# Four-level stack of attention, feed-forward and mixture-of-experts layers

A Trainium2 kernel in raw Bass, and a series of changes to it. Each change is traced through the code, then its result is given.

The kernel keeps the token state `X` in SBUF as 16 pairs of 128 rows and runs nine sublayers over it: attention, feed-forward and a mixture of experts. Each sublayer first works in four groups, where the vector engine and Pool normalise, the tensor engine transposes and projects through `PS`, and the scalar engine copies results back to SBUF. The five attention sublayers then call `pipelined`, in which the vector, scalar, tensor and Pool engines each run their own list of steps, each step lagging the turn by a fixed number of pairs, with two slots chosen by `par`. All engines run their own streams, and counting semaphores such as `sc_ps`, `pt_sb`, `ct_sb`, `o_ps` and `x_ready` order every transfer between them. The eight `PS` banks are shared by many steps, so the waits must keep engines apart by bank as well as by column.

## The inputs

The reference program's inputs, by name, type and shape:

~~~text
x: float32 [32, 64, 128]
ctx_1024: float32 [32, 64, 128]
mask_BxS2_ik0: int32 [32, 64]
mask_Bx1xSxS2_if1: int32 [32, 1, 64, 64]
mask_BxS2_bk0: bool [32, 64]
L0_xattn_WQ: float32 [128, 128]
L0_xattn_WK: float32 [128, 128]
L0_xattn_WV: float32 [128, 128]
L0_xattn_WO: float32 [128, 128]
L0_ffn_U1: float32 [128, 32]
L0_ffn_V1: float32 [32, 512]
L0_ffn_b1: float32 [512]
L0_ffn_U2: float32 [512, 32]
L0_ffn_V2: float32 [32, 128]
L0_ffn_b2: float32 [128]
L1_xattn_Wq: float32 [128, 128]
L1_xattn_bq: float32 [128]
L1_xattn_Aq: float32 [128, 16]
L1_xattn_Bq: float32 [16, 128]
L1_xattn_Wk: float32 [128, 128]
L1_xattn_bk: float32 [128]
L1_xattn_Ak: float32 [128, 16]
L1_xattn_Bk: float32 [16, 128]
L1_xattn_Wv: float32 [128, 128]
L1_xattn_bv: float32 [128]
L1_xattn_Av: float32 [128, 16]
L1_xattn_Bv: float32 [16, 128]
L1_xattn_Wo: float32 [128, 128]
L1_xattn_bo: float32 [128]
L1_xattn_Ao: float32 [128, 16]
L1_xattn_Bo: float32 [16, 128]
L1_ffn_W1: float32 [512, 128]
L1_ffn_b1: float32 [512]
L1_ffn_W2: float32 [128, 512]
L1_ffn_b2: float32 [128]
L1_ffn_scale: float32 []
L2_xattn_Wv: float32 [8, 8]
L2_xattn_Wk: float32 [8, 8]
L2_xattn_Wq: float32 [8, 8]
L2_xattn_Wo: float32 [128, 128]
L2_xattn_bo: float32 [128]
L2_ffn_n1_w: float32 [128]
L2_ffn_n2_w: float32 [128]
L2_ffn_wq: float32 [128, 128]
L2_ffn_wk: float32 [128, 128]
L2_ffn_wv: float32 [128, 128]
L2_ffn_wo: float32 [128, 128]
L2_ffn_qn_w: float32 [8]
L2_ffn_kn_w: float32 [8]
L2_ffn_gate_w: float32 [4, 128]
L2_ffn_e0_up: float32 [256, 128]
L2_ffn_e0_down: float32 [128, 256]
L2_ffn_e1_w1: float32 [256, 128]
L2_ffn_e1_w2: float32 [256, 128]
L2_ffn_e1_down: float32 [128, 256]
L2_ffn_e2_l1: float32 [256, 128]
L2_ffn_e2_l2: float32 [256, 256]
L2_ffn_e2_l3: float32 [256, 256]
L2_ffn_e2_l4: float32 [128, 256]
L2_ffn_e3_down: float32 [128, 128]
L2_ffn_e3_up: float32 [256, 128]
L2_ffn_e3_out: float32 [128, 256]
L3_xattn_ln_x_g: float32 [128]
L3_xattn_ln_x_b: float32 [128]
L3_xattn_ln_l_g: float32 [128]
L3_xattn_ln_l_b: float32 [128]
L3_xattn_q_gamma: float32 [64]
L3_xattn_k_gamma: float32 [64]
L3_xattn_W_q: float32 [128, 128]
L3_xattn_W_kv: float32 [128, 256]
L3_xattn_W_out: float32 [128, 128]
L3_xattn_b_out: float32 [128]
L3_ffn_Wg: float32 [8, 128, 512]
L3_ffn_Wu: float32 [8, 128, 512]
L3_ffn_Wd: float32 [8, 512, 128]
~~~

## The kernel

This version passes the check below. Parts that the changes do not touch are left out, as marked.

~~~python
from contextlib import ExitStack
import concourse.bass as bass
from concourse import mybir
P = 128
B, S, D = 32, 64, 128
NPAIR = B * S // P
NG = 4
PPG = NPAIR // NG
BPG = B // NG
GT = PPG * P
F32 = mybir.dt.float32
BF16 = mybir.dt.bfloat16
ALU = mybir.AluOpType
ACT = mybir.ActivationFunctionType
AX = mybir.AxisListType.X
LN_EPS, RMS_EPS, RMS3_EPS = 1e-5, 1.1920929e-07, 1e-8
FLT_MAX = 3.4028234e38
L0A, L0F, L1A, L1F, L2A, L2F, L2M, L3A, L3F = range(9)
ATT = {L0A: 0, L1A: 1, L2A: 2, L2F: 3, L3A: 4}
NORMS = [1, 1, 1, 1, 1, 2, 1, 3, 1]
TURNS = [1, 1, 1, 1, 1, 1, 1, 2, 1]
def before(counts, k):
    return NG * sum(counts[:k])
X_UPS = [NPAIR if k in ATT else NG for k in range(9)]
def x_after(k):
    return sum(X_UPS[:k + 1])
PACK = [("L0_WQ", 128), ("L0_WK", 128), ("L0_WV", 128), ("L0_WO", 128),
# ... lines 28 to 40 left out
OFF = {}
# ... lines 42 to 45 left out
NPACK = _at
MOE_CHUNKS = [("e2_l1", 0, 0), ("e2_l1", 1, 1), ("e3_down", 0, 2), ("e0_up", 0, 8), ("e0_up", 1, 9),
# ... lines 48 to 50 left out
MOE_IN = {"e2_l2": ([0, 1], 1), "e2_l3": ([6, 7], 6), "e3_up": ([2], 2)}
MOE_OUTS = [(6, 0, "e0_down", (8, 9), 4), (12, 3, "e3_out", (10, 11), 8),
            (14, 2, "e2_l4", (0, 1), 10), (14, 1, "e1_down", (4, 5), 13)]
NCH = len(MOE_CHUNKS)
def acts_through(n):
    return sum(dst is not None for _, _, dst in MOE_CHUNKS[:n + 1])
NACT = acts_through(NCH - 1)
H_PS = {L0F: 0, L1F: NG * 6, L2M: NG * 10, L3F: NG * (10 + NCH)}
H_SB = {L0F: 0, L1F: NG * 6, L2M: NG * 10, L3F: NG * (10 + NACT)}
H_MUL = {L2M: 0, L3F: NG * 2}
NCHUNK3 = 32
def groups(eng, body):
    body(0)
    with eng.Fori(1, NG) as g:
        body(g)
def wait(eng, sem, value):
    if isinstance(value, int) and value <= 0:
        return
    eng.wait_ge(sem, value)
def pipelined(eng, steps, unit=2):
    lo = min(lag for lag, _ in steps)
    hi = max(lag for lag, _ in steps)
    first = hi + hi % 2 + 2
    last = NPAIR + min(lo, 0)
    last -= (last - first) % 2
    def turn(t, static):
        for lag, step in steps:
            p = t - lag
            if static and not 0 <= p < NPAIR:
                continue
            step(p, None)
    for t in range(lo, first):
        turn(t, True)
    with eng.Fori(0, (last - first) // 2) as j:
        for half in range(2):
            for lag, step in steps:
                step(2 * j + (first + half - lag), (first + half - lag) % 2)
    for t in range(last, NPAIR + hi):
        turn(t, True)
def build_program(nc, x, ctx_tok, ctx_T2, mask_q, mask_qk, mask_key, pack, rows, lora_A, lora_B,
                  gate_up, down, out):
    es = ExitStack()
    with es:
        def sb(name, shape, dt=F32):
            return es.enter_context(nc.sbuf_tensor(name, shape, dt))
        def sem(name):
            return es.enter_context(nc.semaphore(name))
        X = sb("X", [P, NPAIR, D])
        Zr = sb("Zr", [P, NPAIR, D])
        CTX = Zr
        arena = sb("arena", [P, 12 * GT])
        W = sb("W", [P, NPACK])
        ROWS = sb("ROWS", [1, 3 * D])
        WGU = sb("WGU", [P, 8, 2, 512])
        WD = sb("WD", [P, 8, 4, D])
        QT = sb("QT", [P, NPAIR, P])
        KT = sb("KT", [P, B, P])
        KT64 = KT[:, 0:B // 2, :].rearrange("p a (b k) -> p (a b) k", k=S)
        V = sb("V", [P, B, D])
        ctx2 = sb("ctx2", [P, BPG, 2, S])
        yT2 = CL = ctx2
        LA = arena[0:16, 0:512].rearrange("p (n d) -> p n d", n=4)
        LB = arena[0:16, 512:1024].rearrange("p (n d) -> p n d", n=4)
        Kx = arena[:, 0:4096].rearrange("p (r b c) -> p r b c", r=2, b=2)
        Qs = sb("Qs", [P, 2, P])
        PR = arena[:, 4096:6144].rearrange("p (r c) -> p r c", r=2)
        arena2 = sb("arena2", [P, 4 * GT])
        PT = arena2[:, :].rearrange("p (r n q) -> p r n q", r=2, n=8)
# ... lines 119 to 131 left out
        yT = arena2[:, 2 * GT:3 * GT]
        Hs = arena[:, :].rearrange("p (n t) -> p n t", n=12)
        oT = arena2[:, 3 * GT:4 * GT]
        sq = arena[:, 2048:3584]
        ss = sb("ss", [P, 128])
        rs = sb("rs", [P, 128])
        qkn = arena[:, 0:1536]
        oddT = sb("oddT", [P, 2, BPG, 4])
        Er = sb("Er", [32, 4, D])
        E2 = sb("E2", [P, 4, 32])
        XO = sb("XO", [32, BPG, S])
        GM = sb("GM", [P, BPG, S])
        lg = sb("lg", [P, PPG, 4])
# ... lines 145 to 179 left out
        BD = sb("BD", [P, 3, 16, 8])
        PS = es.enter_context(nc.psum_tensor("PS", [P, 8, 512], F32))
        PSf = PS[:, :, :].rearrange("p a b -> p (a b)")
        def w(name, i=None, n=128, rows_=P):
            o, size = OFF[name]
            if i is None:
                return W[0:rows_, o:o + size]
            return W[0:rows_, o + i * n:o + (i + 1) * n]
        def col(name, i=0):
            o = OFF[name][0] + i
            return W[:, o:o + 1]
# ... lines 191 to 200 left out
            sem("a_" + n) for n in ("pt_ps", "pt_sb", "vz", "pv", "ct", "o", "kd"))
        h_ps, h_sb, h_mul, acc_ps, o_sb, ot_ps = (sem("f_" + n) for n in ("h_ps", "h_sb", "h_mul", "acc", "o_sb", "ot"))
        e_ps, e_sb, odd_sb, xo_ps, xo_sb, g_ps, g_sb = (
            sem("l_" + n) for n in ("e_ps", "e_sb", "odd", "xo_ps", "xo_sb", "g_ps", "g_sb"))
        lg_ps, gate_v, gate_e, wt_sb, oe_ps, derived = (
            sem("m_" + n) for n in ("lg", "gate_v", "gate_e", "wt", "oe", "derived"))
        sums_sb, n_gate, w_done, moe_sb, x_part, d_ps, n_ms, n_kp = (
            sem(n) for n in ("r_sums", "m_gate2", "m_w", "m_sum", "m_x", "f_down", "n_ms", "n_kp"))
        SMALL = 16 * 6
        TOK = [L0A, L1A, L2A]
        block = es.enter_context(nc.Block())
        @block.sync
        def _(sp):
            sp.dma_start(X[:, :, :], x).then_inc(dma_x, 16)
# ... lines 215 to 217 left out
            for a in range(3):
                with sp.Fori(int(a == 0), NG) as g:
                    sp.wait_ge(kv_ps, NG * a + g)
                    sp.dma_start(ctx2[:, :, :, :], ctx_T2[:, g, :, :, :]).then_inc(dma_ctx2, 16)
            sp.wait_ge(x_ready, x_after(L2M))
            sp.dma_start(CTX[:, :, :], ctx_tok).then_inc(dma_ctx, 16)
            sp.wait_ge(x_ready, x_after(L3F))
            sp.dma_start(out, X[:, :, :]).then_inc(dma_out, 16)
            sp.wait_ge(dma_out, 16)
        @block.gpsimd
        def _(pool):
            pool.memset(zero[:, :], 0.0).then_inc(consts, 1)
            pool.memset(ones_row[:, :], 1.0).then_inc(consts, 1)
            pool.memset(mhalf[:, :], -0.5).then_inc(consts, 1)
            pool.memset(eps_c[:, 0:1], LN_EPS).then_inc(consts, 1)
            pool.memset(eps_c[:, 1:2], RMS_EPS).then_inc(consts, 1)
            pool.memset(eps_c[:, 2:3], 0.0).then_inc(consts, 1)
            pool.memset(causalf[:, :], 0.0).then_inc(consts, 1)
            pool.memset(Vz[:, :, :, :], 0.0).then_inc(consts, 1)
            pool.wait_ge(consts, 8)
            def pick(o, src, pattern, base, cm, op=ALU.not_equal, fill=1.0):
                pool.affine_select(out=o, in_=src, compare_op=op, fill=fill, base=base, pattern=pattern,
                                   channel_multiplier=cm).then_inc(consts, 1)
            pick(ident[:, :], zero[:, 0:P], [[-1, P]], 0, 1)
            pick(hm16a[:, :], mhalf[:, 0:16], [[-8, 16]], 0, 1, ALU.is_ge, 0.0)
# ... lines 243 to 246 left out
            pick(Sel2[:, :, :, :].rearrange("p j c (b r) -> p j c b r", b=8),
                 zero[:, 0:512].rearrange("p (j c b r) -> p j c b r", j=4, c=4, b=8),
                 [[128, 4], [0, 4], [-64, 8], [-2, 4]], -9, 1)
            pool.wait_ge(consts, 14)
            pick(hm16[:, :], hm16a[:, :], [[8, 16]], 7, -1, ALU.is_ge, 0.0)
            pick(mB[:, :, :], mB[:, :, :], [[32, 4], [4, 8]], 3, -1, ALU.is_ge, 0.0)
            pick(hm2[:, :], mhalf[:, 0:2], [[-64, 2]], 0, 1, ALU.is_ge, 0.0)
            pick(low4[:, :, :], zero[:, 0:16].rearrange("p (e j) -> p e j", e=4), [[-1, 4], [1, 4]], 0, 0, ALU.is_ge, 1.0)
            pool.wait_ge(consts, 18)
            pick(hm2[:, :], hm2[:, :], [[64, 2]], 63, -1, ALU.is_ge, 0.0)
            pool.wait_ge(consts, 19)
            pick(sel2f[:, :, :], zero[0:2, 0:P].rearrange("p (b q) -> p b q", b=2), [[-1, 2], [0, S]], 0, 1)
            pool.wait_ge(consts, 20)
            pick(causalf[0:64, :], causalf[0:64, :], [[-1, S]], 0, 1, ALU.is_ge, -1e9)
            pool.wait_ge(consts, 21)
            pick(causalf[64:128, :], causalf[64:128, :], [[-1, S]], 0, 1, ALU.is_ge, -1e9)
            def rstd_of(v, eps, ms=None, kp=None):
                pool.wait_ge(n_aggr, v)
                var, mu = mv[:, :, 1], mv[:, :, 0]
                if ms is not None:
                    pool.tensor_tensor(rstd[:, :], mu, mu, ALU.mult).then_inc(n_ms, 1)
                    pool.wait_ge(n_ms, 2 * ms + 1)
                    pool.tensor_tensor(rstd[:, :], var, rstd[:, :], ALU.add).then_inc(n_ms, 1)
                    pool.wait_ge(n_ms, 2 * ms + 2)
                    var = rstd[:, :]
                pool.tensor_tensor(ve[:, :], var, eps_c[:, eps:eps + 1].to_broadcast([P, PPG]), ALU.add).then_inc(n_ve, 1)
                pool.wait_ge(n_ve, v)
                if kp is None:
                    pool.tensor_tensor(rstd[:, :], ve[:, :], mhalf[:, 0:PPG], ALU.pow).then_inc(n_rstd, 1)
                else:
                    pool.tensor_tensor(ve[:, :], ve[:, :], mhalf[:, 0:PPG], ALU.pow).then_inc(n_kp, 1)
                    pool.wait_ge(n_kp, v)
                    pool.tensor_tensor(rstd[:, :], ve[:, :], kp, ALU.mult).then_inc(n_rstd, 1)
            def norms(k, g, t=0):
                return before(NORMS, k) + NORMS[k] * g + t + 1
            def pairs(a, nh, nk):
                hm = hm16 if nh == 16 else hm2
                nc_ = nh * nk
                kt = KT64 if nk == S else KT[:, :, :]
                def spread(p, par):
                    par = p % 2 if par is None else par
                    wait(pool, sc_ps, NPAIR * a + p - 1)
                    pool.tensor_tensor(Kx[:, par, 1, 0:nc_].rearrange("p (h k) -> p h k", h=nh),
                                       kt[:, 2 * p + 1, :].unsqueeze(1).to_broadcast([P, nh, nk]),
                                       hm[:, :].unsqueeze(2).to_broadcast([P, nh, nk]),
                                       ALU.mult).then_inc(kx_p, 1)
                def normalise(p, par):
                    par = p % 2 if par is None else par
                    pool.wait_ge(rc_sb, NPAIR * a + p + 1)
                    pr = PR[:, par, 0:nc_].rearrange("p (h k) -> p h k", h=nh)
                    pool.tensor_tensor(pr, pr, rc[:, par, 0:nh].unsqueeze(2).to_broadcast([P, nh, nk]),
                                       ALU.mult).then_inc(pn_sb, 1)
                pool.wait_ge(k_sb, NG * (a + 1))
                pipelined(pool, [(-2, spread), (0, normalise)])
            pool.wait_ge(consts_v, 1)
            def group_norms(k, g):
                if k == L0A:
                    rstd_of(norms(k, g), 0, kp=keep[:, :].rearrange("p (g j) -> p g j", j=PPG)[:, g, :])
                elif k == L2M:
                    rstd_of(norms(k, g), 1, ms=NG + g)
                else:
                    rstd_of(norms(k, g), 0)
                if k == L2F:
                    pool.wait_ge(n_done, norms(k, g))
                    pool.tensor_copy(Zr[:, :, :].rearrange("p (g j) d -> p g j d", j=PPG)[:, g], y[:, :, :])\
                        .then_inc(z_copied, 1)
                    rstd_of(norms(k, g, 1), 1, ms=g)
                if k == L3A:
                    rstd_of(norms(k, g, 1), 0)
                    rstd_of(norms(k, g, 2), 0)
                if k in (L2F, L3A):
                    u = NG * (k == L3A) + g
                    n = 128 if k == L2F else 24
                    pool.wait_ge(ss_sb, u + 1)
                    pool.tensor_tensor(rs[:, 0:n], ss[:, 0:n], mhalf[:, 0:n], ALU.pow).then_inc(rs_sb, 1)
            for k in range(9):
                groups(pool, lambda g, k=k: group_norms(k, g))
                if k in ATT:
                    pairs(ATT[k], *((2, 128) if k == L3A else (16, 64)))
        @block.scalar
        def _(act):
# ... lines 328 to 334 left out
            act.dma_start(WD[:, :, :, :], down).then_inc(dma_moe, 16)
            act.wait_ge(consts_v, 1)
            def turned(k, g, t=0):
                return before(TURNS, k) + TURNS[k] * g + t + 1
            def turn_out(k, g, t, outs, scale=None, bias=None):
                act.wait_ge(t_ps, turned(k, g, t))
                for n, o in enumerate(outs):
                    src = PS[:, 7, :]
                    if len(o.shape) == 3:
                        src = src.rearrange("p (b s) -> p b s", s=S)
                    if scale is None:
                        ins = act.activation(o, src, ACT.Copy)
                    else:
                        ins = act.activation(o, src, ACT.Identity, bias=bias if bias is not None else 0.0, scale=scale)
                ins.then_inc(t_sb, 1)
            def pairs(k):
                a = ATT[k]
                L3 = k == L3A
                nc_ = 256 if L3 else 1024
                scale = {L0A: 8 ** -0.5, L1A: 8 ** -0.5, L2A: 128 ** -0.5, L2F: 8 ** -0.5, L3A: 64 ** -0.5}[k]
                def exps(p, par):
                    par = p % 2 if par is None else par
                    act.wait_ge(sub_sb, NPAIR * a + p + 1)
                    act.activation(PR[:, par, 0:nc_], PR[:, par, 0:nc_], ACT.Exp, scale=scale).then_inc(exp_sb, 1)
                def query(p, par):
                    par = p % 2 if par is None else par
                    wait(act, sc_ps, NPAIR * a + p - 1)
                    act.activation(Qs[:, par, :], QT[:, p, :], ACT.Copy).then_inc(qs_sb, 1)
                def values(p, par):
                    par = p % 2 if par is None else par
                    wait(act, pv_ps, NPAIR * a + p - 1)
                    if L3:
                        ins = act.activation(Vz[:, par, :, 0:P], V3p(p), ACT.Copy)
                    else:
                        for h in range(2):
                            dst = Vz[64 * h:64 * h + 64, par, :, :].rearrange("p b (n c) -> p b n c", c=48)[:, :, :, 8 * h:8 * h + 8]
                            src = V3p(p)[64 * h:64 * h + 64].rearrange("p b (n c) -> p b n c", c=16)[:, :, :, 8 * h:8 * h + 8]
                            ins = act.activation(dst, src, ACT.Copy)
                    ins.then_inc(vz_sb, 1)
                def V3p(p):
                    return V[:, :, :].rearrange("p (a b) d -> p a b d", b=2)[:, p]
                def probs_out(p, par):
                    par = p % 2 if par is None else par
                    n = nc_ // P // 2
                    wait(act, pv_ps, NPAIR * a + p - 1)
                    for half in range(2):
                        act.wait_ge(pt_ps, 2 * (NPAIR * a + p) + half + 1)
                        act.activation(PT[:, par, n * half:n * (half + 1), :],
                                       PS[:, 4 + half, 0:n * P].rearrange("p (n q) -> p n q", n=n),
                                       ACT.Copy).then_inc(pt_sb, 1)
                def context_out(p, par):
                    par = p % 2 if par is None else par
                    act.wait_ge(pv_ps, NPAIR * a + p + 1)
                    wait(act, o_ps, NPAIR * a + p - 1)
                    src = PS[:, 6, P * par:P * par + P]
                    if k == L1A:
                        act.activation(cT[:, par, :], src, ACT.Identity, bias=col("c_bv")).then_inc(ct_sb, 1)
                    else:
                        act.activation(cT[:, par, :], src, ACT.Copy).then_inc(ct_sb, 1)
                pipelined(act, [(2, context_out), (0, exps), (-2, query), (0, values), (1, probs_out)])
            def group_work(k, g):
                if k in TOK:
                    a = ATT[k]
                    act.wait_ge(kv_ps, NG * a + g + 1)
                    kdst = KT64.rearrange("p (g b) s -> p g (b s)", b=BPG)[:, g]
                    if k == L1A:
# ... lines 401 to 408 left out
                    else:
                        act.activation(qdst, PS[:, 0, :], ACT.Copy).then_inc(q_sb, 1)
                elif k == L2F:
                    turn_out(k, g, 0, [yT2[:, :, 0, :], yT2[:, :, 1, :], yT[:, :]], scale=col("c_n1"))
                    act.wait_ge(q_ps, NG * 3 + g + 1)
                    act.activation(sq[:, 0:1024], PSf[:, 0:1024], ACT.Square).then_inc(sq_sb, 1)
                    act.wait_ge(qk_turned, g + 1)
                    act.activation(QT[:, :, :].rearrange("p (g j) q -> p g (j q)", j=PPG)[:, g], PS[:, 5, :],
                                   ACT.Identity, scale=col("c_qn")).then_inc(q_sb, 1)
                    act.activation(KT64.rearrange("p (g b) s -> p g (b s)", b=BPG)[:, g], PS[:, 6, :],
                                   ACT.Identity, scale=col("c_kn")).then_inc(k_sb, 1)
                elif k == L3A:
                    turn_out(k, g, 0, [CL[:, :, 1, :], yT[:, :]], scale=col("c_llg"), bias=col("c_llb"))
                    turn_out(k, g, 1, [CL[:, :, 0, :]], scale=col("c_lxg"), bias=col("c_lxb"))
                    act.wait_ge(q_ps, NG * 4 + g + 1)
                    kps = PSf[:, 0:2048].rearrange("p (b c) -> p b c", c=256)
                    act.activation(sq[:, 0:1024].rearrange("p (b c) -> p b c", c=P), kps[:, :, 0:P], ACT.Square)
                    act.activation(sq[:, 1024:1536], PS[:, 4, :], ACT.Square).then_inc(sq_sb, 1)
                    act.activation(V[:, :, :].rearrange("p (g b) d -> p g b d", b=BPG)[:, g], kps[:, :, P:256],
                                   ACT.Copy).then_inc(v_sb, 1)
                    act.wait_ge(qk_turned, NG + g + 1)
                    act.activation(KT[:, :, :].rearrange("p (g b) s -> p g (b s)", b=BPG)[:, g], PSf[:, 2560:3584],
                                   ACT.Identity, scale=col("c_kg")).then_inc(k_sb, 1)
                    act.activation(QT[:, :, :].rearrange("p (g j) q -> p g (j q)", j=PPG)[:, g], PS[:, 7, :],
                                   ACT.Identity, scale=col("c_qg")).then_inc(q_sb, 1)
                elif k == L0F:
                    turn_out(k, g, 0, [yT[:, :]])
# ... lines 436 to 480 left out
        def _(dve):
# ... lines 482 to 485 left out
            def made(ins):
                cv[0] += 1
                ins.then_inc(derived, 1)
            def settle():
                dve.wait_ge(derived, cv[0])
# ... lines 491 to 507 left out
            for n, name in enumerate(("L1_Wq", "L1_Wk", "L1_Wv", "L1_Wo")):
                ins = dve.scalar_tensor_tensor(W1m[:, n, :], PS[:, 0, P * n:P * n + P], 2.0, w(name), ALU.mult, ALU.add)
            ins.then_inc(consts_v, 1)
            dve.wait_ge(dma_x, 16)
            def norm_no(k, g, t=0):
                return before(NORMS, k) + NORMS[k] * g + t + 1
            def turned(k, g, t=0):
                return before(TURNS, k) + TURNS[k] * g + t + 1
            def normalise(v, src, dst, mean=True, free=None):
                for j in range(PPG):
                    ins = dve.bn_stats(st[:, j, :], src(j))
                ins.then_inc(n_stats, 1)
                dve.wait_ge(n_stats, v)
                dve.memset(spare[:, 0:1], 0.0)
                for j in range(PPG):
                    ins = dve.bn_aggr(mv[:, j, :], st[:, j, :])
                ins.then_inc(n_aggr, 1)
                if free:
                    free()
                dve.wait_ge(n_rstd, v)
# ... lines 528 to 534 left out
            def group(T, g):
                return T[:, :, :].rearrange("p (g j) d -> p g j d", j=PPG)[:, g]
            def add_group(k, g, u):
                dve.wait_ge(ot_ps, u)
                dve.tensor_tensor(group(X, g), group(X, g), PS[:, 5, :].rearrange("p (j d) -> p j d", j=PPG),
                                  ALU.add).then_inc(x_ready, 1)
            def pairs(k):
                a = ATT[k]
                L3 = k == L3A
                nh, nk = (2, 128) if L3 else (16, 64)
                nc_ = nh * nk
                hm = hm2 if L3 else hm16
                kt = KT[:, :, :] if L3 else KT64
                def spread(p, par):
                    par = p % 2 if par is None else par
                    wait(dve, sc_ps, NPAIR * a + p - 1)
                    dve.tensor_tensor(Kx[:, par, 0, 0:nc_].rearrange("p (h k) -> p h k", h=nh),
                                      kt[:, 2 * p, :].unsqueeze(1).to_broadcast([P, nh, nk]),
                                      hm[:, :].unsqueeze(2).to_broadcast([P, nh, nk]),
                                      ALU.mult).then_inc(kx_v, 1)
                    if k == L0A:
                        dve.tensor_scalar(kd[:, par, :], identb[:, :], keep[:, :].unsqueeze(2)[:, p, :], None, ALU.mult).then_inc(kd_sb, 1)
                def shift(p, par):
                    par = p % 2 if par is None else par
                    dve.wait_ge(sc_ps, NPAIR * a + p + 1)
                    s = PSf[:, 1024 * par:1024 * par + nc_].rearrange("p (h k) -> p h k", h=nh)
                    dve.tensor_reduce(mx[:, par, 0:nh], s, AX, ALU.max).then_inc(mx_sb, 1)
                    dve.wait_ge(mx_sb, NPAIR * a + p + 1)
                    wait(dve, pt_ps, 2 * (NPAIR * a + p - 1))
                    dve.tensor_tensor(PR[:, par, 0:nc_].rearrange("p (h k) -> p h k", h=nh), s,
                                      mx[:, par, 0:nh].unsqueeze(2).to_broadcast([P, nh, nk]),
                                      ALU.subtract).then_inc(sub_sb, 1)
                def sums(p, par):
                    par = p % 2 if par is None else par
                    dve.wait_ge(exp_sb, NPAIR * a + p + 1)
                    dve.tensor_reduce(sm[:, par, 0:nh], PR[:, par, 0:nc_].rearrange("p (h k) -> p h k", h=nh),
                                      AX, ALU.add).then_inc(sum_sb, 1)
                    dve.wait_ge(sum_sb, NPAIR * a + p + 1)
                    dve.reciprocal(rc[:, par, 0:nh], sm[:, par, 0:nh]).then_inc(rc_sb, 1)
                def add(p, par):
                    par = p % 2 if par is None else par
                    dve.wait_ge(o_ps, NPAIR * a + p + 1)
                    o = PS[:, 7, P * par:P * par + P]
                    if k == L2F:
                        dve.tensor_tensor(Zr[:, p, 32:D], Zr[:, p, 32:D], o[:, 32:D], ALU.add).then_inc(x_ready, 1)
                    else:
                        dve.tensor_tensor(X[:, p, :], X[:, p, :], o, ALU.add).then_inc(x_ready, 1)
                pipelined(dve, [(3, add), (0, shift), (-2, spread), (0, sums)])
            def group_work(k, g):
                src = Zr if k == L2M else X
                v = norm_no(k, g)
                t0 = before(TURNS, k)
                def y_free():
                    if k == L2F:
                        wait(dve, z_copied, g)
                    else:
                        wait(dve, t_ps, t0 + TURNS[k] * g)
                    if k == L1F:
                        wait(dve, e_ps, g)
                normalise(v, lambda j: src[:, PPG * g + j, :], lambda j: y[:, j, :], mean=k != L2M, free=y_free)
                if k == L2F:
                    normalise(norm_no(k, g, 1), lambda j: y[:, j, :], lambda j: yy[:, j, :], mean=False,
                              free=lambda: wait(dve, t_ps, t0 + g))
                if k == L3A:
                    normalise(norm_no(k, g, 1), lambda j: y[:, j, :], lambda j: yy[:, j, :],
                              free=lambda: wait(dve, t_ps, t0 + 2 * g))
                    dve.wait_ge(dma_ctx, 16)
                    normalise(norm_no(k, g, 2), lambda j: CTX[:, PPG * g + j, :], lambda j: y[:, j, :])
                if k in TOK:
                    a = ATT[k]
                    dve.wait_ge(kv_ps, NG * a + g + 1)
                    dve.tensor_copy(V[:, :, :].rearrange("p (g b) d -> p g (b d)", b=BPG)[:, g],
                                    PSf[:, 1024:2048]).then_inc(v_sb, 1)
                if k == L2F:
                    dve.wait_ge(kv_ps, NG * 3 + g + 1)
                    dve.tensor_copy(V[:, :, :].rearrange("p (g b) d -> p g (b d)", b=BPG)[:, g],
                                    PSf[:, 1024:2048]).then_inc(v_sb, 1)
                    dve.wait_ge(sq_sb, g + 1)
                    dve.tensor_reduce(ss[:, 0:128], sq[:, 0:1024].rearrange("p (n d) -> p n d", d=8),
                                      AX, ALU.add).then_inc(sums_sb, 1)
                    dve.wait_ge(sums_sb, g + 1)
                    dve.tensor_scalar(ss[:, 0:128], ss[:, 0:128], 1.0 / 8, RMS_EPS, ALU.mult, ALU.add).then_inc(ss_sb, 1)
                    dve.wait_ge(rs_sb, g + 1)
                    wait(dve, qk_turned, g)
                    dve.tensor_tensor(qkn[:, 0:1024].rearrange("p (n d) -> p n d", d=8),
                                      PSf[:, 0:1024].rearrange("p (n d) -> p n d", d=8),
                                      rs[:, 0:128].unsqueeze(2).to_broadcast([P, 128, 8]), ALU.mult).then_inc(qkn_sb, 1)
                if k == L3A:
                    dve.wait_ge(sq_sb, NG + g + 1)
                    dve.tensor_reduce(ss[:, 0:24], sq[:, :].rearrange("p (n d) -> p n d", d=64),
                                      AX, ALU.add).then_inc(sums_sb, 1)
                    dve.wait_ge(sums_sb, NG + g + 1)
                    dve.tensor_scalar(ss[:, 0:24], ss[:, 0:24], 1.0 / 64, RMS3_EPS ** 2, ALU.mult, ALU.max).then_inc(ss_sb, 1)
                    dve.wait_ge(rs_sb, NG + g + 1)
                    dve.wait_ge(v_sb, NG * 4 + g + 1)
                    dve.wait_ge(qk_turned, NG + g)
                    for h in range(2):
                        dve.tensor_tensor(qkn[:, 0:1024].rearrange("p (b h d) -> p b h d", h=2, d=64)[:, :, h],
                                          PSf[:, 0:2048].rearrange("p (b c) -> p b c", c=256)[:, :, 64 * h:64 * h + 64],
                                          rs[:, h:16:2].unsqueeze(2).to_broadcast([P, BPG, 64]), ALU.mult)
                    dve.tensor_tensor(qkn[:, 1024:1536].rearrange("p (n d) -> p n d", d=64),
                                      PS[:, 4, :].rearrange("p (n d) -> p n d", d=64),
                                      rs[:, 16:24].unsqueeze(2).to_broadcast([P, 8, 64]), ALU.mult).then_inc(qkn_sb, 1)
                if k == L0F:
                    add_group(k, g, g + 1)
                if k == L1F:
                    dve.wait_ge(t_sb, turned(k, g))
                    wait(dve, g_ps, g)
                    yb = yT[:, :].rearrange("p (b s) -> p b s", s=S)
                    dve.tensor_copy(oddT[:, 0, :, :], yb[:, :, 2:10:2])
# ... lines 645 to 662 left out
                if k == L2M:
                    dve.wait_ge(lg_ps, g + 1)
                    q = 7 * g
                    lps = PS[:, 6, 0:16].rearrange("p (j e) -> p j e", e=4)
                    dve.tensor_copy(lg[:, :, :], lps)
                    dve.memset(lgz[:, :, :], 0.0).then_inc(gate_v, 1)
                    dve.wait_ge(gate_v, q + 1)
                    dve.tensor_tensor(fin[:, :, :], lg[:, :, :], lg[:, :, :], ALU.is_equal).then_inc(gate_v, 1)
                    dve.wait_ge(gate_v, q + 2)
                    dve.memset(spare[:, 1:2], 0.0)
                    dve.copy_predicated(lgz[:, :, :], fin[:, :, :], lg[:, :, :]).then_inc(gate_v, 1)
                    dve.wait_ge(gate_v, q + 3)
                    dve.tensor_scalar(lgz[:, :, :], lgz[:, :, :], -FLT_MAX, FLT_MAX, ALU.max, ALU.min)\
                        .then_inc(n_gate, 1)
                    dve.wait_ge(n_gate, 6 * g + 1)
                    dve.tensor_reduce(gmx[:, :], lgz[:, :, :], AX, ALU.max).then_inc(gate_v, 1)
                    dve.wait_ge(gate_v, q + 4)
                    dve.tensor_tensor(lgz[:, :, :], lgz[:, :, :], gmx[:, :].unsqueeze(2).to_broadcast([P, PPG, 4]),
                                      ALU.subtract).then_inc(gate_v, 1)
                    dve.wait_ge(gate_e, g + 1)
                    dve.tensor_reduce(gs[:, :], lgz[:, :, :], AX, ALU.add).then_inc(n_gate, 1)
                    dve.wait_ge(n_gate, 6 * g + 2)
                    dve.reciprocal(gs[:, :], gs[:, :]).then_inc(n_gate, 1)
                    dve.wait_ge(n_gate, 6 * g + 3)
                    dve.tensor_tensor(lgz[:, :, :], lgz[:, :, :], gs[:, :].unsqueeze(2).to_broadcast([P, PPG, 4]),
                                      ALU.mult).then_inc(n_gate, 1)
                    dve.wait_ge(n_gate, 6 * g + 4)
                    pe_ = lgz[:, :, :].unsqueeze(3).to_broadcast([P, PPG, 4, 4])
                    pj = lgz[:, :, :].unsqueeze(2).to_broadcast([P, PPG, 4, 4])
                    dve.tensor_tensor(cmp[:, :, :, :], pj, pe_, ALU.is_gt)
                    dve.tensor_tensor(tie[:, :, :, :], pj, pe_, ALU.is_equal).then_inc(n_gate, 1)
                    dve.wait_ge(n_gate, 6 * g + 5)
                    dve.tensor_tensor(tie[:, :, :, :], tie[:, :, :, :],
                                      low4[:, :, :].unsqueeze(1).to_broadcast([P, PPG, 4, 4]), ALU.mult).then_inc(n_gate, 1)
                    dve.wait_ge(n_gate, 6 * g + 6)
                    dve.tensor_tensor(cmp[:, :, :, :], cmp[:, :, :, :], tie[:, :, :, :], ALU.add).then_inc(gate_v, 1)
                    dve.wait_ge(gate_v, q + 6)
                    dve.tensor_reduce(rank[:, :, :], cmp[:, :, :, :], AX, ALU.add).then_inc(gate_v, 1)
# ... lines 701 to 750 left out
        def _(pe):
# ... lines 752 to 756 left out
            def norm_no(k, g, t=0):
                return before(NORMS, k) + NORMS[k] * g + t + 1
            def turn(k, g, src, v, t=0):
                pe.wait_ge(n_done, v)
                wait(pe, t_sb, before(TURNS, k) + TURNS[k] * g + t)
                for j in range(PPG):
                    ins = pe.transpose(PS[:, 7, P * j:P * j + P], src[:, j, :], ident[:, :])
                ins.then_inc(t_ps, 1)
            def turn_back(u):
                pe.wait_ge(o_sb, u)
                for j in range(PPG):
                    ins = pe.transpose(PS[:, 5, P * j:P * j + P], oT[:, P * j:P * j + P], ident[:, :])
                ins.then_inc(ot_ps, 1)
# ... lines 770 to 789 left out
            def pairs(k):
# ... lines 791 to 794 left out
                def scores(p, par):
# ... lines 796 to 821 left out
                    ins.then_inc(sc_ps, 1)
                def probs(p, par):
                    par = p % 2 if par is None else par
                    n = 1 if L3 else 4
                    pe.wait_ge(pn_sb, NPAIR * a + p + 1)
                    for half in range(2):
                        wait(pe, pt_sb, 2 * (NPAIR * a + p - 1) + half + 1)
                        for i in range(n):
                            c = n * half + i
                            ins = pe.transpose(PS[:, 4 + half, P * i:P * i + P], PR[:, par, P * c:P * c + P], ident[:, :])
                        ins.then_inc(pt_ps, 1)
                def values(p, par):
                    par = p % 2 if par is None else par
                    pe.wait_ge(vz_sb, NPAIR * a + p + 1)
                    pe.wait_ge(pt_sb, 2 * (NPAIR * a + p + 1))
                    wait(pe, ct_sb, NPAIR * a + p)
                    for b in range(2):
                        dst = slice(P * par + 64 * b, P * par + 64 * b + 64)
                        if L3:
                            for h in range(2):
                                ins = pe.matmul(PS[64 * h:64 * h + 64, 6, dst], Vz[:, par, b, 64 * h:64 * h + 64],
                                                PT[:, par, h, 64 * b:64 * b + 64], start=True, stop=True,
# ... lines 844 to 850 left out
                                                    PT[:, par, n, 64 * b:64 * b + 64], start=t == 0, stop=t == 1,
                                                    tile_position=(0, 32 * j), skip_group_check=True)
                    ins.then_inc(pv_ps, 1)
                def output(p, par):
                    par = p % 2 if par is None else par
                    pe.wait_ge(ct_sb, NPAIR * a + p + 1)
                    wait(pe, x_ready, x_after(k) - NPAIR + p)
                    dst = PS[:, 7, P * par:P * par + P]
                    ins = pe.matmul(dst, cT[:, par, :], wo, start=True, stop=bias is None)
                    if bias is not None:
                        ins = pe.matmul(dst, ones_row[:, :], ROWS[:, D * bias:D * bias + D], start=False, stop=True)
                    ins.then_inc(o_ps, 1)
                pipelined(pe, [(2, output), (0, probs), (-2, scores), (0, values)])
            def group_work(k, g):
                t0 = before(TURNS, k)
                if k in TOK:
                    project(k, g)
                elif k == L2F:
                    turn(k, g, yy, norm_no(k, g, 1))
                    pe.wait_ge(t_sb, t0 + g + 1)
                    wait(pe, qkn_sb, g)
                    for j in range(PPG):
                        ins = pe.matmul(PSf[:, 256 * j:256 * j + 256], yT[:, P * j:P * j + P], w("wqkT"), start=True, stop=True)
                    ins.then_inc(q_ps, 1)
                    wait(pe, v_sb, NG * 3 + g)
                    for b in range(BPG):
                        ins = pe.matmul(PSf[:, 1024 + P * b:1024 + P * b + P], yT2[:, b, :, :].rearrange("p a s -> p (a s)"),
                                        w("wvT"), start=True, stop=True)
                    ins.then_inc(kv_ps, 1)
                    pe.wait_ge(qkn_sb, g + 1)
                    wait(pe, k_sb, NG * 3 + g)
                    for j in range(PPG):
                        for i in range(2):
                            ins = pe.transpose(PS[:, 5 + i, P * j:P * j + P], qkn[:, 256 * j + P * i:256 * j + P * i + P], ident[:, :])
                    ins.then_inc(qk_turned, 1)
                elif k == L3A:
                    wait(pe, q_sb, NG * 4 + g)
                    turn(k, g, yy, norm_no(k, g, 1))
                    turn(k, g, y, norm_no(k, g, 2), 1)
# ... lines 890 to 988 left out
                    def downs(n):
                        pe.wait_ge(h_mul, H_MUL[L3F] + NCHUNK3 * g + n + 1)
                        ins = pe.matmul(PS[:, 4, :], WD[:, n // 4, n % 4, :], Hs[:, 2 + n % 3, :], start=n == 0, stop=n == NCHUNK3 - 1)
                        ins.then_inc(d_ps, 1)
# ... lines 993 to 1010 left out
def kernel(**inputs):
# ... lines 1012 to 1017 left out
    def chunks(m):
        return m.reshape(-1, 128, m.shape[1]).transpose(1, 0, 2).reshape(128, -1)
    def low(m):
        return np.concatenate([m, np.zeros((128 - m.shape[0], m.shape[1]), f)])
    def col(v):
        return v.reshape(-1, 128).T
    cols = {
# ... lines 1025 to 1028 left out
        "L2_q": np.tile(a["L2_xattn_Wq"].T, (16, 1)), "L2_k": np.tile(a["L2_xattn_Wk"].T, (16, 1)),
        "L2_v": np.tile(a["L2_xattn_Wv"].T, (16, 1)), "L2_WoT": a["L2_xattn_Wo"].T,
# ... lines 1031 to 1042 left out
        "c_qn": col(np.tile(a["L2_ffn_qn_w"], 16)), "c_kn": col(np.tile(a["L2_ffn_kn_w"], 16)),
        "c_lxg": col(a["L3_xattn_ln_x_g"]), "c_lxb": col(a["L3_xattn_ln_x_b"]),
        "c_llg": col(a["L3_xattn_ln_l_g"]), "c_llb": col(a["L3_xattn_ln_l_b"]),
        "c_qg": col(np.tile(a["L3_xattn_q_gamma"], 2)), "c_kg": col(np.tile(a["L3_xattn_k_gamma"], 2)),
        "c_scale": np.tile(a["L1_ffn_scale"].reshape(1, 1), (128, 1)),
# ... lines 1048 to 1068 left out
    for name, v in arrays.items():
        v = np.ascontiguousarray(v)
        feed[name + "_dram"] = v
        args[name] = nc.dram_tensor(name + "_dram", v.shape, mb.dt.from_np(v.dtype), kind="ExternalInput").ap()
    args["out"] = nc.dram_tensor("out_dram", (P, NPAIR, D), mb.dt.from_np(np.dtype("float32")), kind="ExternalOutput").ap()
# ... lines 1074 to 1078 left out
~~~

## The check

Each version is built for the chip and then run in the instruction-level simulator with its race detector on. The run must end, and the outputs must be finite and agree with the reference within bounds. A version can fail by a data race (a PSUM bank conflict among them), a semaphore race, a deadlock, NaN or inf, wrong values, a read of memory that it has not written, or a refusal by the build. The simulator fills memory that was never written with NaN and refuses most reads of bytes that still belong to an earlier tile.

## Change 1, to the kernel above

This one passes the check and is taken as given; a later change starts from it.

~~~diff
--- before.py
+++ after.py
@@ -204,8 +204,8 @@
             sem("l_" + n) for n in ("e_ps", "e_sb", "odd", "xo_ps", "xo_sb", "g_ps", "g_sb"))
         lg_ps, gate_v, gate_e, wt_sb, oe_ps, derived = (
             sem("m_" + n) for n in ("lg", "gate_v", "gate_e", "wt", "oe", "derived"))
-        sums_sb, n_gate, w_done, moe_sb, x_part, d_ps, n_ms, n_kp = (
-            sem(n) for n in ("r_sums", "m_gate2", "m_w", "m_sum", "m_x", "f_down", "n_ms", "n_kp"))
+        sums_sb, root_sb, n_gate, w_done, moe_sb, x_part, d_ps, n_ms, n_kp = (
+            sem(n) for n in ("r_sums", "r_root", "m_gate2", "m_w", "m_sum", "m_x", "f_down", "n_ms", "n_kp"))
         SMALL = 16 * 6
         TOK = [L0A, L1A, L2A]
         block = es.enter_context(nc.Block())
~~~

## Change 2, to the kernel above

~~~diff
--- before.py
+++ after.py
@@ -626,7 +626,6 @@
                     dve.wait_ge(sums_sb, NG + g + 1)
                     dve.tensor_scalar(ss[:, 0:24], ss[:, 0:24], 1.0 / 64, RMS3_EPS ** 2, ALU.mult, ALU.max).then_inc(ss_sb, 1)
                     dve.wait_ge(rs_sb, NG + g + 1)
-                    dve.wait_ge(v_sb, NG * 4 + g + 1)
                     dve.wait_ge(qk_turned, NG + g)
                     for h in range(2):
                         dve.tensor_tensor(qkn[:, 0:1024].rearrange("p (b h d) -> p b h d", h=2, d=64)[:, :, h],
~~~

The change removes the vector engine's wait on `v_sb` before the L3A multiplies that read `PSf` and write `qkn`. Two things are to be checked: whether those reads of `PSf[:, 0:2048]` are kept apart from the scalar engine's copy of the same banks into `V` wherever they must be, and whether the tensor engine's next writes to those banks come after that copy.

The scalar engine raises `sq_sb` on its second `Square` and only then issues the copy of `kps[:, :, P:256]` into `V`, which raises `v_sb`. `kps` is `PSf[:, 0:2048]`, banks 0 to 3. Before its multiplies the vector engine now waits for `sq_sb`, for its own `sums_sb`, for Pool's `rs_sb`, which rests on the vector engine's `ss_sb`, and for `qk_turned` at `NG + g`, the previous group's count. None of these follows this group's copy. The multiplies read columns 0 to 127 of every 256 while the copy can be reading columns 128 to 255 of the same banks. The Trainium skill, page "PSUM — Partial Sum Buffer", counts two engines reading one bank and quadrant at once as a collision, whatever the bytes, and the readers get wrong data.

Each L3A group on the tensor engine starts with `wait(pe, q_sb, NG * 4 + g)`. The `QT` copy that raises `q_sb` is behind the `V` copy in the scalar engine's FIFO, so the next group's writes follow it. That place holds; the two reads inside one group stay unordered.

Verdict: it fails with a data race.

Result: the version failed with a data race.

~~~text
PsumBankConflict: PSUM bank conflict (core 0): DVE READ(PS) and the earlier Activation READ(PS) both use PSUM bank 0, partitions 0-31, and nothing orders them: the earlier instruction is Activation instruction #638 and engine DVE is only synchronized with Activation instructions through #637. Two engines may not access one 2048-byte PSUM bank within the same 32-partition quadrant at the same time, reads included and whether or not their bytes overlap (here partitions 0-127 on Activation and 0-127 on DVE): the bank is one single-ported RAM per partition and the hardware does not arbitrate. On trn2 the NEFF runs to completion and NRT reports TRAINIUM_NC_ERROR_TYPE_PSUM_COLLISION (NRT_EXEC_COMPLETED_WITH_ERR, code 1004), a colliding read can return corrupted data and a colliding Activation or DVE write is mostly dropped; measured for every pairing of a PE write, an Activation read or write and a DVE read or write in one block, clean across quadrants and across banks. Order the two with a semaphore wait, or put them on different banks. (neuron-cc's scheduler fences such pairs, in a pass concourse does not run; Tile serializes the accesses to each PSUM bank.)
[cut]
~~~

## Change 3, to the kernel above

~~~diff
--- before.py
+++ after.py
@@ -669,7 +669,7 @@
                     dve.wait_ge(gate_v, q + 1)
                     dve.tensor_tensor(fin[:, :, :], lg[:, :, :], lg[:, :, :], ALU.is_equal).then_inc(gate_v, 1)
                     dve.wait_ge(gate_v, q + 2)
-                    dve.memset(spare[:, 1:2], 0.0)
+                    dve.wait_ge(consts_v, 1)
                     dve.copy_predicated(lgz[:, :, :], fin[:, :, :], lg[:, :, :]).then_inc(gate_v, 1)
                     dve.wait_ge(gate_v, q + 3)
                     dve.tensor_scalar(lgz[:, :, :], lgz[:, :, :], -FLT_MAX, FLT_MAX, ALU.max, ALU.min)\
@@ -834,7 +834,7 @@
                     par = p % 2 if par is None else par
                     pe.wait_ge(vz_sb, NPAIR * a + p + 1)
                     pe.wait_ge(pt_sb, 2 * (NPAIR * a + p + 1))
-                    wait(pe, ct_sb, NPAIR * a + p)
+                    wait(pe, ct_sb, NPAIR * a + p - 1)
                     for b in range(2):
                         dst = slice(P * par + 64 * b, P * par + 64 * b + 64)
                         if L3:
~~~

The change replaces the `spare` memset before `copy_predicated` with a wait on `consts_v`, and lowers by one the `ct_sb` count awaited in the tensor engine's `values`. Two things are to be checked: whether `copy_predicated` comes only after the writes of `fin` and `lgz` have landed, and whether `values` writes no columns of `PS` bank 6 that `context_out` has yet to read.

`fin` is written by the `ALU.is_equal` op, which raises `gate_v` to q + 2, and `dve.wait_ge(gate_v, q + 2)` stands before `copy_predicated`. The memset of `lgz` is count q + 1, awaited earlier still. The removed memset wrote only `spare[:, 1:2]`, and the vector engine itself raised `consts_v` long before, so the new wait passes at once. Both writes have landed.

`values(p)` writes 128 columns of bank 6 chosen by `par`; pair p - 2 held them last. `context_out(p - 2)` brings `ct_sb` to `NPAIR * a + p - 1`, exactly the new count, so the columns are free.

`context_out(p - 1)` reads the other columns of that bank and must also be over. `values(p)` waits for `pt_sb` at `2 * (NPAIR * a + p + 1)`, the second increment of `probs_out(p)`. The scalar engine runs `context_out(p - 1)` first and `probs_out(p)` last in turn p + 1, and the Trainium skill, page "PSUM — Partial Sum Buffer", calls its queue strict FIFO. So that read precedes the count, and the bank is free too.

Verdict: it passes the check.

Result: the version passed the check.

## Change 4, on top of change 1

~~~diff
--- before.py
+++ after.py
@@ -135,6 +135,7 @@
         sq = arena[:, 2048:3584]
         ss = sb("ss", [P, 128])
         rs = sb("rs", [P, 128])
+        rt = sb("rt", [P, 128])
         qkn = arena[:, 0:1536]
         oddT = sb("oddT", [P, 2, BPG, 4])
         Er = sb("Er", [32, 4, D])
@@ -314,11 +315,6 @@
                 if k == L3A:
                     rstd_of(norms(k, g, 1), 0)
                     rstd_of(norms(k, g, 2), 0)
-                if k in (L2F, L3A):
-                    u = NG * (k == L3A) + g
-                    n = 128 if k == L2F else 24
-                    pool.wait_ge(ss_sb, u + 1)
-                    pool.tensor_tensor(rs[:, 0:n], ss[:, 0:n], mhalf[:, 0:n], ALU.pow).then_inc(rs_sb, 1)
             for k in range(9):
                 groups(pool, lambda g, k=k: group_norms(k, g))
                 if k in ATT:
@@ -391,7 +387,10 @@
                         act.activation(cT[:, par, :], src, ACT.Identity, bias=col("c_bv")).then_inc(ct_sb, 1)
                     else:
                         act.activation(cT[:, par, :], src, ACT.Copy).then_inc(ct_sb, 1)
-                pipelined(act, [(2, context_out), (0, exps), (-2, query), (0, values), (1, probs_out)])
+                pipelined(act, [(1, probs_out), (2, context_out), (0, exps), (-2, query), (0, values)])
+            def half_root(u, n):
+                act.wait_ge(ss_sb, u + 1)
+                act.activation(rt[:, 0:n], ss[:, 0:n], ACT.Sqrt, scale=0.25).then_inc(root_sb, 1)
             def group_work(k, g):
                 if k in TOK:
                     a = ATT[k]
@@ -412,6 +411,7 @@
                     turn_out(k, g, 0, [yT2[:, :, 0, :], yT2[:, :, 1, :], yT[:, :]], scale=col("c_n1"))
                     act.wait_ge(q_ps, NG * 3 + g + 1)
                     act.activation(sq[:, 0:1024], PSf[:, 0:1024], ACT.Square).then_inc(sq_sb, 1)
+                    half_root(g, 128)
                     act.wait_ge(qk_turned, g + 1)
                     act.activation(QT[:, :, :].rearrange("p (g j) q -> p g (j q)", j=PPG)[:, g], PS[:, 5, :],
                                    ACT.Identity, scale=col("c_qn")).then_inc(q_sb, 1)
@@ -426,6 +426,7 @@
                     act.activation(sq[:, 1024:1536], PS[:, 4, :], ACT.Square).then_inc(sq_sb, 1)
                     act.activation(V[:, :, :].rearrange("p (g b) d -> p g b d", b=BPG)[:, g], kps[:, :, P:256],
                                    ACT.Copy).then_inc(v_sb, 1)
+                    half_root(NG + g, 24)
                     act.wait_ge(qk_turned, NG + g + 1)
                     act.activation(KT[:, :, :].rearrange("p (g b) s -> p g (b s)", b=BPG)[:, g], PSf[:, 2560:3584],
                                    ACT.Identity, scale=col("c_kg")).then_inc(k_sb, 1)
@@ -538,6 +539,18 @@
                 dve.wait_ge(ot_ps, u)
                 dve.tensor_tensor(group(X, g), group(X, g), PS[:, 5, :].rearrange("p (j d) -> p j d", j=PPG),
                                   ALU.add).then_inc(x_ready, 1)
+            def head_factors(u, n, dim, eps, guard):
+                dve.wait_ge(sums_sb, u + 1)
+                dve.tensor_scalar(ss[:, 0:n], ss[:, 0:n], 1.0 / dim, eps, ALU.mult, guard).then_inc(ss_sb, 1)
+                dve.wait_ge(root_sb, u + 1)
+                dve.reciprocal(rs[:, 0:n], rt[:, 0:n]).then_inc(rs_sb, 1)
+                dve.wait_ge(rs_sb, 4 * u + 1)
+                dve.tensor_tensor(rs[:, 0:n], rs[:, 0:n], ss[:, 0:n], ALU.mult).then_inc(rs_sb, 1)
+                dve.wait_ge(rs_sb, 4 * u + 2)
+                dve.scalar_tensor_tensor(rs[:, 0:n], rs[:, 0:n], 0.25, rt[:, 0:n], ALU.mult, ALU.add).then_inc(rs_sb, 1)
+                dve.wait_ge(rs_sb, 4 * u + 3)
+                dve.reciprocal(rs[:, 0:n], rs[:, 0:n]).then_inc(rs_sb, 1)
+                dve.wait_ge(rs_sb, 4 * u + 4)
             def pairs(k):
                 a = ATT[k]
                 L3 = k == L3A
@@ -612,9 +625,7 @@
                     dve.wait_ge(sq_sb, g + 1)
                     dve.tensor_reduce(ss[:, 0:128], sq[:, 0:1024].rearrange("p (n d) -> p n d", d=8),
                                       AX, ALU.add).then_inc(sums_sb, 1)
-                    dve.wait_ge(sums_sb, g + 1)
-                    dve.tensor_scalar(ss[:, 0:128], ss[:, 0:128], 1.0 / 8, RMS_EPS, ALU.mult, ALU.add).then_inc(ss_sb, 1)
-                    dve.wait_ge(rs_sb, g + 1)
+                    head_factors(g, 128, 8, RMS_EPS, ALU.add)
                     wait(dve, qk_turned, g)
                     dve.tensor_tensor(qkn[:, 0:1024].rearrange("p (n d) -> p n d", d=8),
                                       PSf[:, 0:1024].rearrange("p (n d) -> p n d", d=8),
@@ -623,9 +634,7 @@
                     dve.wait_ge(sq_sb, NG + g + 1)
                     dve.tensor_reduce(ss[:, 0:24], sq[:, :].rearrange("p (n d) -> p n d", d=64),
                                       AX, ALU.add).then_inc(sums_sb, 1)
-                    dve.wait_ge(sums_sb, NG + g + 1)
-                    dve.tensor_scalar(ss[:, 0:24], ss[:, 0:24], 1.0 / 64, RMS3_EPS ** 2, ALU.mult, ALU.max).then_inc(ss_sb, 1)
-                    dve.wait_ge(rs_sb, NG + g + 1)
+                    head_factors(NG + g, 24, 64, RMS3_EPS ** 2, ALU.max)
                     dve.wait_ge(v_sb, NG * 4 + g + 1)
                     dve.wait_ge(qk_turned, NG + g)
                     for h in range(2):
~~~

The change computes `rs` with a scalar-engine `Sqrt` into `rt` and four vector-engine steps in `head_factors`, in place of the Pool `pow`, and reorders the scalar engine's steps. Two things are to be checked: whether `head_factors` orders every access to `ss`, `rt` and `rs` through `root_sb` and four `rs_sb` counts per group, and whether the new step order lets every wait be met.

`head_factors` scales `ss` after `sums_sb` and raises `ss_sb`. `half_root` waits for that count, writes `rt` and raises `root_sb`, which the vector engine awaits before reading `rt`. Its four writes of `rs` each raise `rs_sb`, followed by waits for 4u + 1 to 4u + 4. With u from 0 to 7 and Pool's increment gone, exactly 4u counts precede each group. `rt` is rewritten only after the next `ss_sb`, raised behind the vector engine's reads of `rt`; `ss` is reduced anew only after `root_sb` and 4u + 2. All accesses are ordered. With `rt` at half the root of `ss`, the steps form 0.25 * ss / rt + rt, which is the root of `ss`, and take its reciprocal, the value that `pow` gave.

In turn t the scalar engine runs `probs_out(t - 1)`, `context_out(t - 2)`, then `exps(t)`. The first needs `probs(t - 1)`, which rests on `sums(t - 1)` and `exps(t - 1)`. The second needs `values(t - 2)` and `output(t - 4)`. `exps(t)` needs `shift(t)`, behind `add(t - 3)`, which needs `output(t - 3)` of tensor turn t - 1. Each of these scalar waits points to an earlier turn or step. `wait(pe, ct_sb, NPAIR * a + p)` still holds `values(p)` until `context_out(p - 1)` has left bank 6.

Verdict: it passes the check.

Result: the version passed the check.

## Change 5, to the kernel above

~~~diff
--- before.py
+++ after.py
@@ -854,8 +854,8 @@
                 def output(p, par):
                     par = p % 2 if par is None else par
                     pe.wait_ge(ct_sb, NPAIR * a + p + 1)
-                    wait(pe, x_ready, x_after(k) - NPAIR + p)
-                    dst = PS[:, 7, P * par:P * par + P]
+                    wait(pe, x_ready, x_after(k) - NPAIR + p - 1)
+                    dst = PS[:, 6, 256 + P * par:256 + P * par + P]
                     ins = pe.matmul(dst, cT[:, par, :], wo, start=True, stop=bias is None)
                     if bias is not None:
                         ins = pe.matmul(dst, ones_row[:, :], ROWS[:, D * bias:D * bias + D], start=False, stop=True)
~~~

The change makes `output` write its product to columns 256 onward of `PS` bank 6 and lowers by one the `x_ready` count that it awaits. Two things are to be checked: whether `add` reads the same `PS` columns that `output` writes for a pair, and whether the lower `x_ready` count still keeps `output` from overwriting a slot before its earlier result is consumed.

`output` now fills `PS[:, 6, 256 + P * par:256 + P * par + P]`, while `add` still takes `o = PS[:, 7, P * par:P * par + P]`. The columns differ, so `add` would sum something other than the product. It waits for the `o_ps` count of its pair, so that fault acts only after the pair's `output` has finished.

The new `x_ready` count asks for `add` through pair p - 2, the last holder of the slot with that parity. By count the slot is free.

The bank is not. `context_out` reads `PS[:, 6, P * par:P * par + P]`. In L0A the tensor engine issues `values(1)`, then `output(0)` once `ct_sb` is 1. `context_out(1)` waits for `pv_ps` at 2, reached when `values(1)` ends, and for `o_ps` at `NPAIR * a + p - 1`, which is 0 and returns at once. So the scalar engine can read columns 128 to 255 while the tensor engine writes columns 256 to 383 of the same bank and quadrants, a collision whatever the columns. It strikes during `output(0)`, before any `add` can start.

Verdict: it fails with a data race.

Result: the version failed with a data race.

~~~text
PsumBankConflict: PSUM bank conflict (core 0): Activation READ(PS) and the earlier PE WRITE(PS) both use PSUM bank 6, partitions 0-31, and nothing orders them: the earlier instruction is PE instruction #133 and engine Activation is only synchronized with PE instructions through #132. Two engines may not access one 2048-byte PSUM bank within the same 32-partition quadrant at the same time, reads included and whether or not their bytes overlap (here partitions 0-127 on PE and 0-127 on Activation): the bank is one single-ported RAM per partition and the hardware does not arbitrate. On trn2 the NEFF runs to completion and NRT reports TRAINIUM_NC_ERROR_TYPE_PSUM_COLLISION (NRT_EXEC_COMPLETED_WITH_ERR, code 1004), a colliding read can return corrupted data and a colliding Activation or DVE write is mostly dropped; measured for every pairing of a PE write, an Activation read or write and a DVE read or write in one block, clean across quadrants and across banks. Order the two with a semaphore wait, or put them on different banks. (neuron-cc's scheduler fences such pairs, in a pass concourse does not run; Tile serializes the accesses to each PSUM bank.)
[cut]
~~~

## Change 6, on top of change 4

~~~diff
--- before.py
+++ after.py
@@ -592,7 +592,7 @@
                         dve.tensor_tensor(Zr[:, p, 32:D], Zr[:, p, 32:D], o[:, 32:D], ALU.add).then_inc(x_ready, 1)
                     else:
                         dve.tensor_tensor(X[:, p, :], X[:, p, :], o, ALU.add).then_inc(x_ready, 1)
-                pipelined(dve, [(3, add), (0, shift), (-2, spread), (0, sums)])
+                pipelined(dve, [(0, shift), (-2, spread), (0, sums), (3, add)])
             def group_work(k, g):
                 src = Zr if k == L2M else X
                 v = norm_no(k, g)
~~~

The change moves `add` from first to last in the vector engine's list of pipelined steps, its lag of 3 unchanged. Two things are to be checked: whether the `x_ready` count that `output` awaits can always be reached with `add` behind `shift`, `spread` and `sums`, and whether `add` reads each `PS` bank 7 slot before `output` writes that slot again.

`output(p)` waits for `x_ready` at `x_after(k) - NPAIR + p`, which counts `add` through pair p - 1. So `output(t - 2)`, first in the tensor engine's turn t, needs `add(t - 3)`, now last in the vector engine's turn t. Ahead of it, `shift(t)` and `spread(t + 2)` need `scores(t)`, issued in tensor turn t - 2, and `sums(t)` needs `exps(t)`. On the scalar engine `exps(t)` stands behind `probs_out(t - 1)` and `context_out(t - 2)`, which need `probs(t - 1)`, `values(t - 2)` and `output(t - 4)`. `add(t - 3)` itself needs `output(t - 3)`. All of these tensor steps are issued before `output(t - 2)`, so the count is reached.

Bank 7 has two slots of 128 columns chosen by `par`, and pair p reuses the slot of pair p - 2. `output(p)` waits for the count that `add(p - 1)` raises, and the vector queue is FIFO, so `add(p - 2)` has read by then. `add(p)` waits for `o_ps` at `NPAIR * a + p + 1`, raised by `output(p)`. Write and read alternate, for the slot and for the whole bank.

Verdict: it passes the check.

Result: the version passed the check.
